# A change to a kernel

A Trainium2 kernel in raw Bass. Each change is traced through the code before it is run; then its result is given, and at the end why.

## The inputs

The reference program's inputs, by name, type and shape:

~~~text
L0_attn_x: float32 [8, 512, 128]
L0_attn_Wq: float32 [128, 1024]
L0_attn_bq: float32 [1024]
L0_attn_Wk: float32 [128, 64]
L0_attn_bk: float32 [64]
L0_attn_Wv: float32 [128, 64]
L0_attn_bv: float32 [64]
L0_attn_Wo: float32 [1024, 128]
L0_attn_bo: float32 [128]
L0_ffn_gate_w: float32 [128, 8]
L0_ffn_gate_b: float32 [8]
L0_ffn_w1: float32 [8, 128, 128]
L0_ffn_b1: float32 [8, 128]
L0_ffn_w2: float32 [8, 128, 128]
L0_ffn_b2: float32 [8, 128]
L0_ffn_w3: float32 [8, 128, 128]
L0_ffn_b3: float32 [8, 128]
~~~

## The kernel

This version passes the check below. Parts that the changes do not touch are left out, as marked.

~~~python
from contextlib import ExitStack
import concourse.bass as bass
from concourse import mybir
F32 = mybir.dt.float32
F32R = mybir.dt.float32r
ALU = mybir.AluOpType
ACT = mybir.ActivationFunctionType
AX = mybir.AxisListType
P = 128
EPS = 1e-5
def wait(engine, semaphore, value):
    if isinstance(value, int) and value <= 0:
        return
    engine.wait_ge(semaphore, value)
def at(start, count=1):
    return slice(start, start + count) if isinstance(start, int) else bass.ds(start, count)
def macaron_kernel(nc, x, Wq, bq, Wk, bk, Wv, bv, Wo, bo, gate_w, gate_b, w1, b1, w2, b2, w3, b3, out):
    B, S, D = x.shape
    E = gate_w.shape[1]
    DK = Wk.shape[1]
    H = Wq.shape[1] // DK
    TPB = S // P
    NT = B * TPB
    NCH = H * DK // P
    SLOT = 32
    GROUPS = B // TPB
    QUADS = H // TPB
# ... lines 28 to 30 left out
    NQ = B * QUADS
# ... lines 32 to 34 left out
    with ExitStack() as ctx:
# ... lines 36 to 50 left out
        R_B1, R_B2, R_B3, R_BQ, R_BO, R_BK, ROWS = 0, E, 2 * E, 3 * E, 3 * E + NCH, 3 * E + NCH + 1, 3 * E + NCH + 2
        bcol = sb("bcol", [P, ROWS])
        nb1 = sb("nb1", [P, E])
        nb3 = sb("nb3", [P, E])
# ... lines 55 to 57 left out
        stats = sb("stats", [P, NT, 6])
# ... lines 59 to 73 left out
        US = sb("sum_picksT", [P, 2, PAIRS, 2, S])
        picksT = US[:, 0, :, :, :].rearrange("p c h s -> p (c h s)").rearrange("p (u b t) -> p u b t", u=2, b=B)
        t1 = xn[:, :, :, :].rearrange("p u j d -> p u (j d)")
        t2 = sb("t2", [P, 2, S])
        VB = t2[:, 1, :].rearrange("p (j d) -> p j d", j=TPB)
        wraw = [picksT[:, 0, :, :].rearrange("p b t -> p (b t)"), picksT[:, 1, :, :].rearrange("p b t -> p (b t)"),
# ... lines 80 to 87 left out
        R = sb("R", [P, 3 * E, S], F32R)
        QH = [R[:, r:r + PAIRS, :] for r in (0, PAIRS, 14, 16)]
        QL = [R[:, r:r + PAIRS, :] for r in (2 * PAIRS, 3 * PAIRS, 18, 20)]
        XA = R[:, 2 * TPB:2 * TPB + 2, :]
        KH = R[:, 2 * TPB + 2:2 * TPB + 4, :]
# ... lines 93 to 102 left out
        OT = sb("OT_xnT", [P, NCH, S])
# ... lines 104 to 123 left out
        MR = sb("MR", [P, 2, PAIRS, S], F32R)
        xh = R[:, 0:E, :]
        xl = R[:, E:2 * E, :]
# ... lines 127 to 129 left out
        h2h, h2l = (R[:, 2 * E + 2 * k:2 * E + 2 * k + 2, :] for k in range(2, 4))
# ... lines 131 to 141 left out
        s_wl = sem("weights_low")
# ... lines 143 to 145 left out
        s_gb = sem("gate_bias_loaded")
# ... lines 147 to 150 left out
        s_bc = sem("bias_columns")
        s_nb = sem("negated_b1_b3")
        s_stats = sem("token_stats")
# ... lines 154 to 156 left out
        def ffn_sems(f):
            names = ("xn_done", "xn_transposed", "xnT_ready", "logits_done", "lgs_rows", "largest", "gate_exp", "sum_inverted",
                     "probs_ready", "probs_transposed", "probs_taken", "wtk_ready", "picks_transposed", "wT_ready",
                     "ind_taken", "wsum_done", "wd_written", "l1_done", "l2_done", "l3_done", "relu2_done", "l3_drained",
# ... lines 161 to 163 left out
        F = [ffn_sems(0), ffn_sems(1)]
        s_wb = [sem(f"wb_loaded{e}") for e in range(E)]
        s_choice = sem("gate_chain")
        s_b2m, s_b2 = sem("W2_b1_product"), sem("b2_shifted")
# ... lines 168 to 187 left out
        def ring_table():
            uses, drained_by = {}, []
            def use(name, *drains):
                assert name not in uses
                uses[name] = len(drained_by)
                drained_by.append(drains)
# ... lines 194 to 200 left out
        use0, slot0, wait_drained0 = ring_table()
        use, slot, wait_drained = ring_table()
# ... lines 203 to 234 left out
        def full_steps(g):
            b, i = g // QUADS, g % QUADS
            steps = ["q", "q2"] if g % 2 == 0 and g + 2 < NQ else []
# ... lines 238 to 250 left out
            return len([step for step in full_steps(g) if step not in ("turn", "weigh", "gate1")]) > 0
# ... lines 252 to 278 left out
        for g in range(1, NQ):
# ... lines 280 to 282 left out
            for what in full_steps(g):
# ... lines 284 to 293 left out
                elif what == "first_turns":
                    use("first_turns", (F[1]["x_low"], 2))
# ... lines 296 to 304 left out
        TAIL = {0: [("reciprocals", NQ - 1), ("turn", 2), ("normal", 3)],
                1: [("turn", 3), ("normal", 4)],
                2: [("scale", NQ - 1), ("turn", 4), ("normal", 5)],
                3: [("out", B - 1), ("turn", 5), ("logits", 4), ("normal", 6)],
                4: [("turn", 6), ("logits", 5)],
                5: [("moments", 8), ("logits", 6), ("root", 8)],
                6: [("invert", 8), ("normal", 7)],
                7: [("turn", 7)],
                8: [("logits", 7), ("largest", 1), ("exp", 1)],
                9: [("invert_sum", 1), ("probs", 1)],
                10: [("turn_probs", 1), ("choose", 0)],
# ... lines 316 to 334 stand in the diff
            else:
                steps = []
# ... lines 337 to 345 stand in the diff
            return b + 1 if f else b + 1 - TPB
        UNIT_USES = {"layer1": lambda f, u: [(F[f]["h1_ready"], u + 1)], "layer2": lambda f, u: [(F[f]["relu2_done"], 2 * u + 2)],
                     "layer3": lambda f, u: [(F[f]["l3_drained"], u + 1)], "sums": lambda f, g: [(s_sz, NQ)],
                     "turn": lambda f, b: [(F[f]["x_high"], b + 1)],
                     "logits": lambda f, b: [(F[f]["lgs_rows"], rows_count(f, b))],
# ... lines 351 to 363 stand in the diff
                use0((kind, arg), *UNIT_USES[kind](0, arg))
        for kind, arg in unit_steps(1):
            if kind in UNIT_USES:
                use(("late", kind, arg), *UNIT_USES[kind](1, arg))
        def unit_pair(f, kind, arg):
            return ring[slot(("late", kind, arg)) if f else slot0((kind, arg))]
        def wait_unit(engine, f, kind, arg):
            if f:
                wait_drained(engine, ("late", kind, arg))
            else:
                wait_drained0(engine, (kind, arg))
        def expert_pair(f, layer, u):
# ... lines 376 to 381 stand in the diff
                 slice(NT // 2, NT - TPB), slice(NT - TPB, NT)]
        BY_POOL = ((1, 2, 3, 4), (1, 4))
        def by_dve(f):
            return [b for b in range(B) if b not in BY_POOL[f]]
        def copied(f, b):
            return len(BY_POOL[0]) * f + BY_POOL[f].index(b) + 1
        @block.sync
        def _(sp):
            def load_x(b):
                sp.dma_start(xs[:, TPB * b:TPB * (b + 1), :], x[b].rearrange("(p j) d -> p j d", p=P)).then_inc(s_x[b], 16)
            def load_split(k):
                src = Wq if k == 3 else (w1, w2, w3)[k].rearrange("e d o -> d e o")
                dst = wraw[k] if k == 3 else wraw[k].rearrange("p (e o) -> p e o", e=E)
# ... lines 395 to 404 left out
            for b in range(TPB, B):
# ... lines 406 to 416 left out
            def send_weights(f, g, turned):
                s = F[f]
                sp.wait_ge(s["wT_ready"], g + 1)
# ... lines 420 to 450 left out
            def place_max_row(g):
                wait(sp, s_mt, g + 2)
# ... lines 453 to 455 left out
            def spread_sums(g):
                wait(sp, s_sz, g + 1)
                wait(sp, s_rc, g)
# ... lines 459 to 461 left out
            def send_reciprocals(g):
                wait(sp, s_rc, g + 1)
                sp.dma_start(rzd[g % 2].rearrange("u c (q r) -> (u c q) r", q=16), rc).then_inc(s_rzd, 16)
                wait(sp, s_rzd, 16 * (g + 1))
                wait(sp, s_sc, g - 1)
# ... lines 467 to 469 left out
            def attention():
                sp.wait_ge(s_wl, 4)
# ... lines 472 to 492 left out
            sp.wait_ge(s_out, 16 * B)
        @block.gpsimd
        def _(pool):
# ... lines 496 to 499 left out
            def add_exp(g, c):
                for t in range(1, TPB):
                    pool.wait_ge(s_exp, UNITS * g + TPB * c + t + 1)
                    if t == 1:
                        wait(pool, s_sf, g - 1)
# ... lines 505 to 508 left out
                    pool.tensor_tensor(US[:, g % 2, c, :, :], first, PU[:, TPB * c + t, :, :], ALU.add).then_inc(s_ua, 1)
            def xa_low(b):
                pool.wait_ge(s_xtd, b + 1)
                pool.wait_ge(s_xah, b + 1)
                pool.tensor_tensor(XA[:, 1, :], xaT, XA[:, 0, :].bitcast(F32), ALU.subtract).then_inc(s_xal, 1)
            def q_rest(g):
                for c in range(PAIRS):
                    pool.wait_ge(s_qc, PAIRS * g + c + 1)
                    pool.wait_ge(s_qh, PAIRS * g + c + 1)
                    pool.tensor_tensor(QL[g % len(QL)][:, c, :], q_whole(g)[:, c, :], QH[g % len(QH)][:, c, :].bitcast(F32), ALU.subtract
                                       ).then_inc(s_ql, 1)
            def add_bias(b):
# ... lines 521 to 524 left out
                pool.tensor_tensor(xb, xb, wTs[:, :].unsqueeze(1).to_broadcast([P, TPB, D]), ALU.add).then_inc(s_xb, 1)
            def weight_low(k):
# ... lines 527 to 529 left out
                pool.tensor_tensor(lo, wraw[k], hi.bitcast(F32), ALU.subtract).then_inc(s_wl, 1)
            def x_low(f, b):
                s = F[f]
                pool.wait_ge(s["x_high"], b + 1)
                pool.tensor_tensor(xl[:, b, :], xnT(f, b), xh[:, b, :].bitcast(F32), ALU.subtract).then_inc(s["x_low"], 1)
            def minus_ones():
                pool.memset(NEG[:, :].bitcast(F32), 0.0).then_inc(s_neg, 1)
                for par in range(2):
                    pool.wait_ge(s_neg, par + 1)
                    pool.memset(NEG[DK * par:DK * par + 1, :].bitcast(F32), -1.0).then_inc(s_neg, 1)
# ... lines 540 to 549 stand in the diff
                split2(0, 0)
            def split2(f, u):
                s, (high, low) = F[f], h2_of(u)
                for k in range(1 if u >= NU - 2 else 2):
                    pool.wait_ge(s["h2_high"], 2 * u + k + 1)
                    pool.tensor_tensor(low[:, k, :], t2[:, k, :], high[:, k, :].bitcast(F32), ALU.subtract
                                       ).then_inc(s["h2_ready"], 1)
            def units(f):
                for stage, arg in unit_steps(f):
                    if stage == "layer2":
                        split2(f, arg)
                    elif stage == "turn":
                        x_low(f, arg)
            def add_update(f, b):
                pool.wait_ge(s_uc, copied(f, b))
                xb = xs[:, TPB * b:TPB * (b + 1), :].rearrange("p j d -> p (j d)")
                pool.tensor_tensor(xb, xb, wb1[:, b - 1, :], ALU.add).then_inc(s_u, 1)
# ... lines 567 to 590 left out
        def _(pe):
            def warm(bank, count):
                for _ in range(count):
                    pe.transpose(bank[:, 0:P], ident[:, :], ident[:, :])
# ... lines 595 to 597 left out
            pe.transpose(head_pair("rows")[:, 0, 0:ROWS], brow[:, :], ident[0:ROWS, 0:ROWS]).then_inc(s_bt, 1)
            def product(pair, layer, e, high, low, low_ready=None):
# ... lines 600 to 603 left out
                for k in range(2):
                    if low_ready is not None:
                        pe.wait_ge(*low_ready(k))
                    mm = pe.matmul(pair[:, k, :], whi[:, layer, e, :], low[:, k, :], start=False, stop=True)
                return mm
            def layer1(f, u):
                s, p, e = F[f], u // E, u % E
                pe.wait_ge(s["x_low"], 2 * (p + 1))
                pe.wait_ge(s_wl, 1)
                wait_unit(pe, f, "layer1", u)
                product(expert_pair(f, 1, u), 0, e, xh[:, 2 * p:2 * p + 2, :], xl[:, 2 * p:2 * p + 2, :]).then_inc(s["l1_done"], 1)
            def layer2(f, u):
                s = F[f]
                pe.wait_ge(s["h1_high"], u + 1)
                pe.wait_ge(s_wl, 2)
                wait_unit(pe, f, "layer2", u)
                pair, e = expert_pair(f, 2, u), u % E
                for k in range(2):
# ... lines 622 to 624 left out
                    pe.matmul(pair[:, k, :], whi[:, 1, e, :], h1l[u % 2][:, k, :], start=False, stop=True).then_inc(s["l2_done"], 1)
            def layer3(f, u):
# ... lines 627 to 630 left out
                pe.wait_ge(s["h2_high"], 2 * u + 2)
                pe.wait_ge(s_wl, 3)
                wait_unit(pe, f, "layer3", u)
                if u == NU - 2:
                    product(expert_pair(f, 3, u), 2, u % E, h2h, h2l, lambda k: (s["h2_tail"], 1) if k else (s["h2_ready"], 2 * u + 1)
                            ).then_inc(s["l3_done"], 1)
                    return
                product(expert_pair(f, 3, u), 2, u % E, h2h, h2l, lambda k: (s["h2_ready"], 2 * u + k + 1)).then_inc(s["l3_done"], 1)
            def last_layer3(f, u):
# ... lines 640 to 643 left out
                for k in range(2):
                    pe.wait_ge(s["h2_high"], 2 * u + k + 1)
# ... lines 646 to 649 left out
                    else:
                        pe.wait_ge(s["h2_ready"], 2 * (NU - 1))
                    pe.matmul(pair[:, k, :], whi[:, 2, e, :], low[:, k, :], start=False, stop=True).then_inc(s["l3_done"], 1)
# ... lines 653 to 656 left out
            def logits(f, b, bank):
# ... lines 658 to 660 left out
            def turn_probs(f, g, bank):
# ... lines 662 to 664 left out
            def turn_weights(f, g, bank):
                s = F[f]
                pe.wait_ge(s["wtk_ready"], g + 1)
                pe.transpose(bank, wtk[:, g, :, :].rearrange("p e t -> p (e t)"), ident[:, :]).then_inc(s["picks_transposed"], 1)
            def turn_indicators(bank):
                for g in range(GROUPS):
                    mm = pe.transpose(bank[:, P * g:P * (g + 1)], ind[:, TPB * TPB * g:TPB * TPB * (g + 1), :].rearrange("p t e -> p (t e)"),
                                      ident[:, :])
                return mm
            def head():
                warm(turned_bank(2), 8)
                for b in range(TPB):
                    if b % 2 == 0:
                        wait_drained0(pe, ("turns", b))
                    turn_x(0, b, turned_bank(b))
                pe.wait_ge(s_gb, 16 * (1 + TPB))
# ... lines 681 to 699 stand in the diff
                    mm = pe.transpose(bank[:, P * k:P * (k + 1)], columns(k), ident[:, :])
                return mm
            def early_gate(g, n):
                s = F[1]
                wait_drained(pe, ("gate", g, n))
                for kind, b in EARLY[g, n]:
                    bank = early_bank(g, n, kind)
                    if kind == "logits":
# ... lines 708 to 712 left out
                    elif kind == "probs":
                        pe.wait_ge(s["probs_ready"], 1)
                        turn(bank, lambda k: GW[1][0]["prs"][:, P * k:P * (k + 1)]).then_inc(s["probs_transposed"], 1)
                    else:
                        turn_weights(1, 0, bank[:, 0:P])
# ... lines 718 to 721 left out
                    pe.wait_ge(s["xn_done"], b + 1)
                    turn(ring[slot("first_turns")][:, b, :], lambda k: xn[:, b, k, :]).then_inc(s["xn_transposed"], 1)
            def units(f):
                s = F[f]
                for stage, arg in unit_steps(f):
                    if stage == "layer1":
                        layer1(f, arg)
                    elif stage == "layer2":
# ... lines 730 to 735 stand in the diff
                        if stage == "sums":
                            sums(arg, bank)
                        elif stage == "turn":
                            turn_x(f, arg, bank)
                        elif stage == "logits":
                            logits(f, arg, bank)
                        elif stage == "out":
                            out_proj(arg, bank)
                        elif stage == "turn_probs":
                            turn_probs(f, arg, bank)
                        elif stage == "picks":
                            turn_weights(f, arg, bank[:, 0:P])
# ... lines 748 to 750 left out
            def update(f):
                s = F[f]
                warm(expert_pair(f, 2, NU - 1)[:, 0, :], 14 if f else 10)
# ... lines 754 to 756 left out
                for b in range(B - 2 if f == 0 else B):
                    apply_update(f, b)
            def apply_update(f, b):
# ... lines 760 to 767 left out
                rows = slice(SLOT * (b % TPB), SLOT * (b % TPB + 1))
                pe.matmul(bank[:, :], indT[rows, b // TPB, :], VB[rows].rearrange("p j d -> p (j d)"), start=True, stop=True,
                          tile_position=(rows.start, 0)).then_inc(s["update_done"], 1)
            def x_turn(b, bank):
                pe.wait_ge(s_axn, b + 1)
                for j in range(TPB):
                    mm = pe.transpose(bank[:, P * j:P * (j + 1)], xn[:, 0, j, :], ident[:, :])
                mm.then_inc(s_xt, 1)
# ... lines 776 to 778 left out
            def v_proj(b, bank):
                for j in range(TPB):
                    mm = pe.matmul(bank[:, DK * j:DK * (j + 1)], xaT[:, P * j:P * (j + 1)], wvs[:, :], start=True, stop=True)
                mm.then_inc(s_vf, 1)
# ... lines 783 to 794 left out
            def scores_for_max(g, u):
# ... lines 796 to 802 left out
                for par in range(2):
                    rows = slice(DK * par, DK * (par + 1))
                    mm = pe.matmul(banks[:, par, :], QH[g % len(QH)][rows, c, P * j:P * (j + 1)], KH[rows, g // QUADS % 2, :],
                                   start=True, stop=True)
                mm.then_inc(s_s, 1)
            def scores(g, u):
# ... lines 809 to 831 left out
                for par, rows in both:
                    mm = pe.matmul(banks[:, par, :], less[rows, :], MR[rows, g % 2, c, :], start=False, stop=True)
                mm.then_inc(s_st, 1)
            def sums(g, bank):
                pe.wait_ge(s_ua, (TPB - 1) * PAIRS * (g + 1))
                for par in range(2):
                    for c in range(PAIRS):
                        row = SLOT * (PAIRS * par + c)
                        mm = pe.matmul(bank[row:row + SLOT, :], ones[:, 0:SLOT], US[:, g % 2, c, par, :], start=True, stop=True,
                                       tile_position=(0, row))
                mm.then_inc(s_sf, 1)
# ... lines 843 to 853 left out
            def weigh(g, c, t):
# ... lines 855 to 857 left out
                for row in range(0, P, SLOT):
                    par, d = row // DK, row % DK
                    mm = pe.matmul(weigh_bank(g, c)[row:row + SLOT, :], Vn[:, g // QUADS % 2, t, d:d + SLOT],
                                   PU[:, TPB * c + t, par, :], start=(t == 0), stop=(t == TPB - 1), tile_position=(0, row))
                mm.then_inc(s_pv, 1)
            def out_proj(b, bank):
# ... lines 864 to 866 left out
                for j in range(TPB):
                    tokens = slice(P * j, P * (j + 1))
                    for c in range(NCH):
                        mm = pe.matmul(bank[:, tokens], OT[:, c, tokens], wos[:, c, :], start=(c == 0), stop=(c == NCH - 1))
                mm.then_inc(s_op, 1)
            def attention():
# ... lines 873 to 879 left out
                pe.wait_ge(s_wl, 4)
                pe.wait_ge(s_uc, copied(0, 3))
                for what, g, u in first_order():
# ... lines 883 to 897 left out
                    else:
# ... lines 899 to 903 left out
                        elif (g, u) == (0, 2):
                            pe.wait_ge(F[0]["x_updated"], by_dve(0).index(B - 1) + 1)
# ... lines 906 to 909 left out
                for g in range(1, NQ):
# ... lines 911 to 916 left out
                    for step in full_steps(g):
                        if step == "q":
                            q_proj(g + 2)
                        elif step == "q2":
                            q_proj(g + 3)
                            if i == 2 and b + 1 < B:
# ... lines 923 to 947 left out
                                k_proj(b + 1, misc_bank(g, "k"))
                            if turns_x(g):
                                x_turn(b + 1, misc_bank(g, "x_turn"))
            head()
            units(0)
            update(0)
            attention()
            units(1)
# ... lines 956 to 961 stand in the diff
                if u == NU - 1:
                    for k in range(2):
                        act.wait_ge(s["l2_done"], 2 * u + k + 1)
                        if k:
                            act.wait_ge(s["h2_tail"], 1)
                        else:
                            act.wait_ge(s["h2_ready"], 2 * (u - 1) + 1)
                        act.activation(t2[:, k, :], expert_pair(f, 2, u)[:, k, :], ACT.Relu, bias=bcol[:, e:e + 1]
                                       ).then_inc(s["relu2_done"], 1)
                        act.wait_ge(s["relu2_done"], 2 * u + k + 1)
# ... lines 972 to 984 stand in the diff
            def exp_again():
                act.activation(gst[:, 1, 3:4], epsb[:, 0:1], ACT.Exp, scale=-1.0)
            def root(k):
                act.wait_ge(s_var, k + 1)
                act.activation(std[:, PARTS[k]], mv[:, PARTS[k], 1], ACT.Sqrt, bias=epsb[:, 0:1]).then_inc(s_std, 1)
            def take_x(f, b, bank):
                s = F[f]
                act.wait_ge(s["xn_transposed"], b + 1)
                act.copy(xnT(f, b), bank).then_inc(s["xnT_ready"], 1)
                act.copy(xh[:, b, :], bank).then_inc(s["x_high"], 1)
            def scaled_probs(f, g):
                s, prs = F[f], GW[f][g]["prs"]
                act.wait_ge(s["sum_inverted"], g + 1)
                act.activation(prs, prs, ACT.Identity, scale=gst[:, g, 2:3]).then_inc(s["probs_ready"], 1)
            def head():
                s = F[0]
                for r, a in ((R_B1, b1), (R_B2, b2), (R_B3, b3), (R_BQ, bq.rearrange("(c p) -> c p", p=P)),
                             (R_BO, bo.rearrange("(c p) -> c p", p=P))):
                    act.dma_start(brow[r:r + a.shape[0], :], a).then_inc(s_rows, 16)
                for c in range(2):
                    act.dma_start(brow[R_BK:R_BK + 1, DK * c:DK * (c + 1)], bk.rearrange("(c p) -> c p", p=DK)).then_inc(s_rows, 16)
                root(0)
# ... lines 1007 to 1016 stand in the diff
                def x_high(b):
# ... lines 1018 to 1041 stand in the diff
                act.activation(GW[f][b // TPB]["lgs"][rows, :], bank[rows, :], ACT.Identity, bias=gbc[rows, 0:1]).then_inc(s["lgs_rows"], 1)
            def gate_exp(f, g):
                s = F[f]
                act.wait_ge(s["largest"], g + 1)
                act.activation(GW[f][g]["prs"], GW[f][g]["lgs"], ACT.Exp, bias=gst[:, g, 0:1], accum_out=gst[:, g, 1:2]
                               ).then_inc(s["gate_exp"], 1)
            def attention_normal(b):
                act.wait_ge(s_nmr, 2 if b == 0 else 3 if b < 3 else 4)
                wait(act, s_xt, b)
                if b == B - 1:
                    act.wait_ge(s_et, TPB - 1)
                normal(b, s_axn, 0)
            def normal(b, done, home=None):
                for j in range(TPB):
                    t = TPB * b + j
                    ins = act.activation(xn[:, b % 2 if home is None else home, j, :], xs[:, t, :], ACT.Identity, bias=nmr[:, t:t + 1], scale=rstd[:, t:t + 1])
                ins.then_inc(done, 1)
            def early_normal(b):
                act.wait_ge(s_nmr, 5)
                if b < 2:
                    act.wait_ge(s_vf, B - 1)
                else:
                    act.wait_ge(s_et, b - 1)
                normal(b, s_en)
            def first_normals():
                act.wait_ge(s_vf, B)
                act.wait_ge(s_nmr, 5)
                for b in range(2):
                    normal(b, F[1]["xn_done"])
            def early_gate(g, n):
                s = F[1]
                for kind, b in EARLY.get((g, n), []):
                    bank = early_bank(g, n, kind)
                    if kind == "logits":
                        logit_rows(1, b, bank)
                    elif kind == "turn":
                        act.wait_ge(s_et, b + 1)
                        act.copy(exT, bank).then_inc(s_ex, 1)
                    elif kind == "picks":
                        act.wait_ge(s["picks_transposed"], 1)
                        act.wait_ge(s_xb, B)
                        act.copy(GW[1][0]["wT"], bank[:, 0:P]).then_inc(s["wT_ready"], 1)
            def units(f):
                s = F[f]
                moments_of = {2: 5, 3: 5, 7: 7} if f else {b: 1 for b in range(TPB, B)}
                for stage, arg in unit_steps(f):
# ... lines 1088 to 1091 left out
                    elif stage == "normal":
                        act.wait_ge(s_nmr, moments_of.get(arg, 6))
                        wait(act, s["xn_transposed"], arg - 1)
                        normal(arg, s["xn_done"])
                    elif stage == "turn":
                        if f:
                            act.wait_ge(s_sf, NQ)
                            if arg >= TPB + 2:
                                act.wait_ge(s["x_low"], arg - TPB + 1)
# ... lines 1101 to 1109 left out
                    elif stage == "picks":
                        bank = unit_pair(f, stage, arg)[:, 0, :]
                        act.wait_ge(s["picks_transposed"], 3)
                        act.copy(GW[f][1]["wT"], bank[:, 0:P]).then_inc(s["wT_ready"], 1)
                        act.copy(indT.rearrange("p g t -> p (g t)"), bank[:, P:3 * P]).then_inc(s["ind_taken"], 1)
            def x_turned(b, bank):
                act.wait_ge(s_xt, b + 1)
                act.copy(xaT, bank).then_inc(s_xtd, 1)
                act.copy(XA[:, 0, :], bank).then_inc(s_xah, 1)
            def k_high(b, bank):
                act.wait_ge(s_kf, b + 1)
                act.activation(KH[:, b % 2, :], bank, ACT.Identity, bias=bcol[:, R_BK:R_BK + 1]).then_inc(s_kh, 1)
# ... lines 1122 to 1132 left out
            def exponent(g, u):
# ... lines 1134 to 1141 left out
                act.activation(PU[:, u, :, :], ring[slot(("scores", g, u))][:, :, :], ACT.Exp, scale=SCALE).then_inc(s_exp, 1)
            def take_sums(g, bank):
                act.wait_ge(s_sf, g + 1)
                wait(act, s_zc, 16 * HPQ * g)
                act.copy(SZ[:, :], bank).then_inc(s_sz, 1)
            def take_pair(g, c):
                act.wait_ge(s_pv, UNITS * g + TPB * (c + 1))
                wait(act, s_sc, g - 1)
                act.copy(OZ[:, g % 2, c, :], weigh_bank(g, c)).then_inc(s_oz, 1)
            def copy_update(f, b):
                act.wait_ge(F[f]["update_done"], b + 1)
                act.copy(wb1[:, b - 1, :], update_banks[b % len(update_banks)][:, :]).then_inc(s_uc, 1)
            def attention():
                act.activation(gst[:, 1, 3:4], epsb[:, 0:1], ACT.Sqrt)
                copy_update(0, 1)
                act.activation(NEG4, ones[:, :], ACT.Identity, scale=-1.0).then_inc(s_neg4, 1)
# ... lines 1158 to 1170 left out
                for g in range(NQ):
# ... lines 1172 to 1184 left out
                    if g == NQ - 1:
                        for b2 in range(2):
                            act.wait_ge(F[1]["xn_transposed"], b2 + 1)
                            act.copy(xh[:, b2, :], ring[slot("first_turns")][:, b2, :]).then_inc(F[1]["x_high"], 1)
# ... lines 1189 to 1222 left out
        def _(dve):
            for t in (gws, gbc, vacc):
                ins = dve.memset(t[tuple(slice(None) for _ in t.shape)], 0.0)
            ins.then_inc(s_zero, 1)
# ... lines 1227 to 1231 left out
            def ln_link(ins):
                ln_count[0] += 1
                ins.then_inc(s_ln, 1)
                dve.wait_ge(s_ln, ln_count[0])
            def tile_stats(b):
                for j in range(TPB):
                    ins = dve.bn_stats(stats[:, at(TPB * b + j), :].rearrange("p o k -> p (o k)"),
                                       xs[:, at(TPB * b + j), :].rearrange("p o d -> p (o d)"))
                return ins
            def moments(k):
                for t in range(PARTS[k].start, PARTS[k].stop):
                    ins = dve.bn_aggr(mv[:, t, :], stats[:, t, :])
                ins.then_inc(s_var, 1)
            def split1_high(f, u):
                s, e = F[f], u % E
                dve.wait_ge(s["l1_done"], u + 1)
                wait(dve, s["l2_done"], 2 * (u - 1))
                dve.tensor_scalar(h1h[u % 2], expert_pair(f, 1, u)[:, :, :], nb1[:, e:e + 1], None, ALU.max).then_inc(s["h1_high"], 1)
            def split1_low(f, u):
                s, e = F[f], u % E
                z = expert_pair(f, 1, u)[:, :, :]
                dve.wait_ge(s["h1_high"], u + 1)
                dve.scalar_tensor_tensor(out=h1l[u % 2], in0=z, scalar=nb1[:, e:e + 1], in1=h1h[u % 2].bitcast(F32), op0=ALU.max,
                                         op1=ALU.subtract).then_inc(s["h1_ready"], 1)
            def split1(f, u):
                split1_high(f, u)
                split1_low(f, u)
            def split2_second(f, u):
                s, (high, low) = F[f], h2_of(u)
                dve.wait_ge(s["h2_high"], 2 * u + 2)
                dve.tensor_tensor(low[:, 1, :], t2[:, 1, :], high[:, 1, :].bitcast(F32), ALU.subtract).then_inc(s["h2_tail"], 1)
            def invert(k):
# ... lines 1264 to 1277 left out
            def head():
                s = F[0]
                for half in range(2):
                    for b in (2 * half, 2 * half + 1):
                        ins = stats_of(b)
                    ins.then_inc(s_stats, 1)
                    dve.wait_ge(s_stats, half + 1)
                    moments(half)
                for b in range(TPB):
                    if b % 2 == 0:
                        invert(b // 2)
                    wait(dve, s["xn_transposed"], b - 1)
                    for j in range(TPB):
                        t = TPB * b + j
                        ins = dve.tensor_scalar(xn[:, b % 2, j, :], xs[:, t, :], mean[:, t:t + 1], rstd[:, t:t + 1],
                                                ALU.subtract, ALU.mult)
# ... lines 1294 to 1317 stand in the diff
            def reduce3(f, u):
                s, p, e = F[f], u // E, u % E
                dve.wait_ge(s_wb[e], 16 * (B // 2 * f + p + 1))
                if u == NU - 1:
                    for k in range(2):
                        dve.wait_ge(s["l3_done"], u + k + 1)
                        z = expert_pair(f, 3, u)[:, k, :]
                        dve.scalar_tensor_tensor(out=z, in0=z, scalar=nb3[:, e:e + 1], in1=PU[:, e, k, :], op0=ALU.max,
                                                 op1=ALU.mult, accum_out=vacc[:, e, p + k:p + k + 1]).then_inc(s["l3_drained"], 1)
                    return
                dve.wait_ge(s["l3_done"], u + 1)
                z = expert_pair(f, 3, u)[:, :, :]
                dve.scalar_tensor_tensor(out=z, in0=z, scalar=nb3[:, e:e + 1], in1=PU[:, e, :, :], op0=ALU.max,
                                         op1=ALU.mult, accum_out=vacc[:, e, p:p + 1]).then_inc(s["l3_drained"], 1)
            chain = [0]
            def choice_link(ins):
                chain[0] += 1
                ins.then_inc(s_choice, 1)
                dve.wait_ge(s_choice, chain[0])
            def largest(f, g):
                s = F[f]
                dve.wait_ge(s["lgs_rows"], rows_count(f, TPB * g + TPB - 1))
                dve.tensor_reduce(gst[:, g, 0:1], GW[f][g]["lgs"], AX.X, ALU.max, negate=True).then_inc(s["largest"], 1)
            def inverted_sum(f, g):
                s = F[f]
                dve.wait_ge(s["gate_exp"], g + 1)
                dve.reciprocal(gst[:, g, 2:3], gst[:, g, 1:2]).then_inc(s["sum_inverted"], 1)
            def choose_first(f, banks):
# ... lines 1346 to 1352 left out
                choice_link(dve.scalar_tensor_tensor(out=tb, in0=oh1, scalar=-2.0, in1=pt, op0=ALU.mult, op1=ALU.add))
# ... lines 1354 to 1368 left out
            def choose_late(f, part, bank):
# ... lines 1370 to 1376 left out
                elif part == 1:
                    first_of_equals(ta, oh1)
                    choice_link(dve.scalar_tensor_tensor(out=tb, in0=oh1, scalar=-2.0, in1=pt, op0=ALU.mult, op1=ALU.add))
                elif part == 2:
                    largest_prob(tb, ta)
                else:
                    first_of_equals(ta, tb)
                    choice_link(dve.tensor_tensor(by_batch(ind[:, t, :]), by_column(oh1), by_column(tb), ALU.add))
                    dve.tensor_tensor(by_expert(wtk[:, 1, :, :]), by_batch(ind[:, t, :]), by_column(pt), ALU.mult).then_inc(s["wtk_ready"], 1)
            def units(f):
                s = F[f]
                for stage, arg in unit_steps(f):
                    if stage == "split":
                        if arg == 0:
                            dve.wait_ge(s["wd_written"], 16)
                        split1(f, arg)
# ... lines 1393 to 1399 stand in the diff
                    elif stage == "scale":
                        scale(arg)
                    elif stage == "out":
                        add_y(arg, unit_pair(f, stage, arg)[:, 0, :])
                        dve.wait_ge(s_ya, B)
                        tile_stats(arg).then_inc(s_stats, 1)
                    elif stage == "moments":
                        dve.wait_ge(s_stats, 9 if f else 3)
                        moments(arg)
                    elif stage == "invert":
                        invert(arg)
                    elif stage == "largest":
                        largest(f, arg)
                    elif stage == "invert_sum":
                        inverted_sum(f, arg)
                    elif stage == "choose":
                        choose_late(f, arg, unit_pair(f, "turn_probs", 1)[:, 0, :])
                    elif stage == "picks":
                        dve.wait_ge(s["picks_transposed"], 4)
                        dve.tensor_reduce(wsum[:, :], unit_pair(f, stage, arg)[:, 1, 0:NT * E].rearrange("p (g e t) -> p e g t", g=GROUPS, e=E),
                                          AX.XY, ALU.add).then_inc(s["wsum_done"], 1)
                        dve.wait_ge(s["wsum_done"], 1)
                        dve.scalar_tensor_tensor(out=hv[:, :], in0=bcol[:, R_B3:R_B3 + E], scalar=0.5, in1=wsum[:, :], op0=ALU.mult,
                                                 op1=ALU.mult).then_inc(s["hv_ready"], 1)
            def update(f):
                s = F[f]
                dve.wait_ge(s["l3_drained"], NU + 1)
                dve.tensor_reduce(vv[:, :], vacc[:, :, :], AX.X, ALU.add).then_inc(s["v_chain"], 1)
# ... lines 1428 to 1430 left out
                dve.scalar_tensor_tensor(out=vrep, in0=vv[:, :].unsqueeze(1).to_broadcast(tiles), scalar=0.5,
                                         in1=hv[:, :].unsqueeze(1).to_broadcast(tiles), op0=ALU.mult, op1=ALU.add).then_inc(s["v_ready"], 1)
# ... lines 1433 to 1439 left out
            def add_update(f, b):
                dve.wait_ge(F[f]["update_done"], b + 1)
                xb = xs[:, TPB * b:TPB * (b + 1), :].rearrange("p j d -> p (j d)")
                dve.tensor_tensor(xb, xb, update_banks[b % len(update_banks)][:, :], ALU.add).then_inc(F[f]["x_updated"], 1)
            def k_low(b, bank):
                dve.wait_ge(s_kh, b + 1)
                dve.scalar_tensor_tensor(out=KL[:, b % 2, :], in0=bank, scalar=bcol[:, R_BK:R_BK + 1],
                                         in1=KH[:, b % 2, :].bitcast(F32), op0=ALU.add, op1=ALU.subtract).then_inc(s_kl, 1)
            def v_bias(b, bank):
                dve.wait_ge(s_vf, b + 1)
                dve.tensor_tensor(Vn[:, b % 2], bank[:, 0:TPB * DK].rearrange("p (j d) -> p j d", j=TPB),
                                  bvb[:, :].unsqueeze(1).to_broadcast([P, TPB, DK]), ALU.add).then_inc(s_v, 1)
# ... lines 1452 to 1467 left out
            def max_turned(g, bank):
                dve.wait_ge(s_mf, g + 2)
                wait(dve, s_mrow, 32 * (g - 1))
                dve.tensor_copy(mT[0:2 * UNITS, :], bank[0:2 * UNITS, 0:P]).then_inc(s_mt, 1)
            def reciprocals(g):
                dve.wait_ge(s_zc, 16 * HPQ * (g + 1))
                wait(dve, s_rzd, 16 * g)
                dve.reciprocal(rc, zc).then_inc(s_rc, 1)
            def scale(g):
# ... lines 1477 to 1479 left out
                if i == 0:
                    wait(dve, s_op, g // QUADS)
                dve.tensor_tensor(OT[:, PAIRS * i:PAIRS * (i + 1), :], OZ[:, g % 2, :, :], rzb[:, g % 2, :, :], ALU.mult
                                  ).then_inc(s_sc, 1)
            def add_y(b, bank):
# ... lines 1485 to 1487 left out
                dve.tensor_tensor(xb, xb, bank.rearrange("p (j d) -> p j d", j=TPB), ALU.add).then_inc(s_ya, 1)
            def stats_of_y(b):
                dve.wait_ge(s_ya, b + 1)
                ins = tile_stats(b)
                if b in (TPB - 1, B - 2):
                    ins.then_inc(s_stats, 1)
            def attention():
                dve.wait_ge(F[0]["x_updated"], 1)
                tile_stats(0).then_inc(s_stats, 1)
                dve.wait_ge(s_stats, 4)
# ... lines 1498 to 1509 left out
                updated_stats(2).then_inc(s_stats, 1)
                dve.wait_ge(s_stats, 5)
# ... lines 1512 to 1522 left out
                for g in range(NQ):
# ... lines 1524 to 1540 left out
                    if g == 1:
                        for b2 in range(TPB - 1, B):
                            ins = updated_stats(b2)
                        ins.then_inc(s_stats, 1)
                    elif g == 3:
                        invert(5)
                    elif g == 2:
                        dve.wait_ge(s_stats, 6)
# ... lines 1549 to 1553 left out
                    if g == NQ - 1:
                        for b2 in range(2):
                            dve.wait_ge(F[1]["x_high"], b2 + 1)
                            dve.tensor_tensor(xl[:, b2, :], ring[slot("first_turns")][:, b2, :], xh[:, b2, :].bitcast(F32),
                                              ALU.subtract).then_inc(F[1]["x_low"], 1)
                    if g >= 2 and whole_array(g):
                        scale(g - 2)
                    if g == MOMENTS4:
                        dve.wait_ge(s_stats, 7)
# ... lines 1563 to 1565 left out
                    elif g == NQ - 1:
                        dve.wait_ge(s_stats, 8)
# ... lines 1568 to 1587 left out
def kernel(**inputs):
# ... lines 1589 to 1594 left out
    for name in _INS:
        a = _np.ascontiguousarray(inputs[name])
        arrays[f"in_{name}"] = a
        args.append(nc.dram_tensor(f"in_{name}", a.shape, _mybir.dt.from_np(a.dtype), kind="ExternalInput").ap())
    shape = inputs["L0_attn_x"].shape
    args.append(nc.dram_tensor("out_0", shape, _mybir.dt.float32, kind="ExternalOutput").ap())
# ... lines 1601 to 1603 left out
~~~

## The check

Each version is built for the chip and then run in the instruction-level simulator with its race detector on. The run must end, and the outputs must be finite and agree with the reference within bounds. A version can fail by a data race, a semaphore race, a deadlock, NaN or inf, wrong values, a read of memory that it has not written, or a refusal by the build. The simulator fills memory that was never written with NaN and refuses most reads of bytes that still belong to an earlier tile.

## Change 1, to the kernel above

~~~diff
--- before.py
+++ after.py
@@ -316,19 +316,21 @@
                 11: [("choose", 1), ("choose", 2)],
                 12: [("choose", 3)],
                 13: [("picks", 1)]}
-        GATE1 = {0: [("moments", 2), ("root", 2)],
-                 1: [("invert", 2), ("normal", 4)],
-                 2: [("turn", 4), ("normal", 5)],
-                 3: [("turn", 5), ("logits", 4), ("normal", 6)],
-                 4: [("turn", 6), ("logits", 5), ("normal", 7)],
-                 5: [("turn", 7), ("logits", 6)],
-                 6: [("logits", 7), ("largest", 1), ("exp", 1)],
-                 7: [("invert_sum", 1), ("probs", 1)],
-                 8: [("turn_probs", 1), ("choose", 0)],
-                 9: [("choose", 1)],
-                 10: [("choose", 2)],
-                 11: [("choose", 3)],
-                 12: [("picks", 1)]}
+        GATE1 = {0: [("stats", 4)],
+                 1: [("stats", 5), ("stats", 6)],
+                 2: [("stats", 7), ("moments", 2), ("root", 2)],
+                 3: [("invert", 2), ("normal", 4)],
+                 4: [("turn", 4), ("normal", 5)],
+                 5: [("turn", 5), ("logits", 4), ("normal", 6)],
+                 6: [("turn", 6), ("logits", 5), ("normal", 7)],
+                 7: [("turn", 7), ("logits", 6)],
+                 8: [("logits", 7), ("largest", 1), ("exp", 1)],
+                 9: [("invert_sum", 1), ("probs", 1)],
+                 10: [("turn_probs", 1), ("choose", 0)],
+                 11: [("choose", 1)],
+                 12: [("choose", 2)],
+                 13: [("choose", 3)],
+                 14: [("picks", 1)]}
         def unit_steps(f):
             if f:
                 steps = [("layer1", 0), ("split", 0), ("sums", NQ - 1), ("normal", 2), ("layer1", 1), ("split", 1), ("layer2", 0)]
@@ -337,9 +339,15 @@
             for u in range(NU):
                 if u + 2 < NU:
                     steps += [("layer1", u + 2), ("split", u + 2)]
+                if f == 0 and u == 0:
+                    steps.append(("first_weights", 0))
+                if f == 0 and u == 1:
+                    steps.append(("reduce", 0))
                 if u + 1 < NU:
                     steps.append(("layer2", u + 1))
                 steps.append(("layer3", u))
+                if f or u:
+                    steps.append(("reduce", u))
                 steps += (TAIL if f else GATE1).get(u, [])
             return steps
         def rows_count(f, b):
@@ -351,13 +359,13 @@
                      "out": lambda f, b: [(s_ya, B)],
                      "turn_probs": lambda f, g: [(F[f]["probs_taken"], 1)],
                      "picks": lambda f, g: [(F[f]["wT_ready"], 2), (F[f]["ind_taken"], 1), (F[f]["wsum_done"], 1)]}
-        use0("rows", (s_bc, 1), (s_b2, 1))
-        for b in range(0, TPB, 2):
-            use0(("turns", b), (F[0]["x_high"], b + 2))
-        use0("logits", (F[0]["gate_exp"], 1))
+        use0("rows", (s_bc, 1))
+        use0(("turns", 0), (F[0]["x_high"], 2), (F[0]["x_low"], 2))
+        use0(("turns", 2), (F[0]["x_high"], TPB))
+        use0("logits", (F[0]["gate_exp"], 1), (s_b2, 1))
         use0(("layer1", 0), (F[0]["h1_ready"], 1))
+        use0(("turn_probs", 0), (F[0]["wT_ready"], 1))
         use0(("layer1", 1), (F[0]["h1_ready"], 2))
-        use0(("turn_probs", 0), (F[0]["wT_ready"], 1))
         use0(("layer2", 0), (F[0]["relu2_done"], 2))
         for kind, arg in unit_steps(0):
             if kind in UNIT_USES:
@@ -376,6 +384,7 @@
             return unit_pair(f, f"layer{layer}", u)
         def head_pair(name):
             return ring[slot0(name)]
+        b2_bank = head_pair("logits")[:, 1, E:2 * E]
         def turned_bank(b):
             return head_pair(("turns", b - b % 2))[:, b % 2, :]
         PARTS = [slice(0, 2 * TPB), slice(2 * TPB, NT // 2), slice(NT // 2, NT), slice(0, TPB), slice(TPB, 3 * TPB), slice(3 * TPB, NT), slice(0, NT // 2),
@@ -540,10 +549,9 @@
                 pool.wait_ge(s_neg, 3)
             def head():
                 pool.wait_ge(F[0]["xn_done"], TPB)
-                x_low(0, 0)
-                x_low(0, 1)
                 weight_low(0)
                 weight_low(1)
+                pool.wait_ge(F[0]["x_low"], 2)
                 x_low(0, 2)
                 x_low(0, 3)
                 weight_low(2)
@@ -681,19 +689,16 @@
                 wait_drained0(pe, "logits")
                 for b in range(TPB):
                     logits(0, b, head_pair("logits")[:, 0, :])
+                layer1(0, 0)
                 pe.wait_ge(s_w[1], 16)
                 pe.wait_ge(s_bc, 1)
                 for e in range(E):
-                    mm = pe.matmul(head_pair("rows")[:, 1, e:e + 1], wraw[1][:, P * e:P * (e + 1)], bcol[:, R_B1 + e:R_B1 + e + 1],
+                    mm = pe.matmul(b2_bank[:, e:e + 1], wraw[1][:, P * e:P * (e + 1)], bcol[:, R_B1 + e:R_B1 + e + 1],
                                    start=True, stop=True)
                 mm.then_inc(s_b2m, 1)
-                layer1(0, 0)
                 wait_drained0(pe, ("turn_probs", 0))
                 turn_probs(0, 0, head_pair(("turn_probs", 0))[:, 0, :])
                 layer1(0, 1)
-                wait_drained0(pe, ("layer2", 0))
-                warm(head_pair(("layer2", 0))[:, 0, :], 20)
-                turn_weights(0, 0, head_pair(("turn_probs", 0))[:, 1, 3 * P:4 * P])
                 layer2(0, 0)
             def turn(bank, columns):
                 for k in range(TPB):
@@ -730,6 +735,8 @@
                         layer2(f, arg)
                     elif stage == "layer3":
                         layer3(f, arg)
+                    elif stage == "first_weights":
+                        turn_weights(f, 0, head_pair(("turn_probs", 0))[:, 1, 3 * P:4 * P])
                     elif stage in UNIT_USES:
                         wait_unit(pe, f, stage, arg)
                         bank, other = (unit_pair(f, stage, arg)[:, k, :] for k in range(2))
@@ -956,6 +963,16 @@
             update(1)
         @block.scalar
         def _(act):
+            def relu2_half(f, u, k):
+                s = F[f]
+                e = R_B2 + u % E
+                act.wait_ge(s["l2_done"], 2 * u + k + 1)
+                wait(act, s["h2_ready"], 2 * (u - 1) + k + 1)
+                act.activation(t2[:, k, :], expert_pair(f, 2, u)[:, k, :], ACT.Relu, bias=bcol[:, e:e + 1]
+                               ).then_inc(s["relu2_done"], 1)
+                wait(act, s["l3_done"], u)
+                act.wait_ge(s["relu2_done"], 2 * u + k + 1)
+                act.copy(h2h[:, k, :], t2[:, k, :]).then_inc(s["h2_high"], 1)
             def relu2(f, u):
                 s = F[f]
                 e = R_B2 + u % E
@@ -972,13 +989,7 @@
                         act.copy(h2_of(u)[0][:, k, :], t2[:, k, :]).then_inc(s["h2_high"], 1)
                     return
                 for k in range(2):
-                    act.wait_ge(s["l2_done"], 2 * u + k + 1)
-                    wait(act, s["h2_ready"], 2 * (u - 1) + k + 1)
-                    act.activation(t2[:, k, :], expert_pair(f, 2, u)[:, k, :], ACT.Relu, bias=bcol[:, e:e + 1]
-                                   ).then_inc(s["relu2_done"], 1)
-                    wait(act, s["l3_done"], u)
-                    act.wait_ge(s["relu2_done"], 2 * u + k + 1)
-                    act.copy(h2h[:, k, :], t2[:, k, :]).then_inc(s["h2_high"], 1)
+                    relu2_half(f, u, k)
             def weight_high(k):
                 act.wait_ge(s_w[k], 16)
                 act.copy(wqhi[:, :] if k == 3 else whi[:, k, :, :].rearrange("p e o -> p (e o)"), wraw[k]).then_inc(s_wh, 1)
@@ -1007,10 +1018,8 @@
                 act.wait_ge(s_bt, 1)
                 act.copy(bcol[:, :], head_pair("rows")[:, 0, 0:ROWS]).then_inc(s_bc, 1)
                 root(1)
+                weight_high(0)
                 exp_again()
-                act.wait_ge(s_bc, 1)
-                act.activation(nb1[:, :], bcol[:, R_B1:R_B1 + E], ACT.Identity, scale=-1.0).then_inc(s_nb, 1)
-                act.activation(nb3[:, :], bcol[:, R_B3:R_B3 + E], ACT.Identity, scale=-1.0).then_inc(s_nb, 1)
                 def x_turned(b):
                     act.wait_ge(s["xn_transposed"], b + 1)
                     act.copy(xnT(0, b), turned_bank(b)).then_inc(s["xnT_ready"], 1)
@@ -1018,24 +1027,27 @@
                     act.copy(xh[:, b, :], turned_bank(b)).then_inc(s["x_high"], 1)
                 x_turned(0)
                 x_turned(1)
+                x_turned(2)
                 x_high(0)
-                x_turned(2)
+                x_turned(3)
                 x_high(1)
-                x_turned(3)
-                weight_high(0)
+                act.wait_ge(s_bc, 1)
+                act.activation(nb1[:, :], bcol[:, R_B1:R_B1 + E], ACT.Identity, scale=-1.0).then_inc(s_nb, 1)
+                act.activation(nb3[:, :], bcol[:, R_B3:R_B3 + E], ACT.Identity, scale=-1.0).then_inc(s_nb, 1)
+                weight_high(1)
                 x_high(2)
-                x_high(3)
-                weight_high(1)
                 act.wait_ge(s["largest"], 1)
                 act.activation(GW[0][0]["prs"], head_pair("logits")[:, 0, :], ACT.Exp, bias=gst[:, 0, 0:1], accum_out=gst[:, 0, 1:2]
                                ).then_inc(s["gate_exp"], 1)
+                x_high(3)
                 scaled_probs(0, 0)
                 weight_high(2)
+                act.wait_ge(s_b2, 1)
+                act.wait_ge(s_wl, 3)
+                relu2_half(0, 0, 0)
                 act.wait_ge(s["picks_transposed"], 1)
                 act.copy(GW[0][0]["wT"], head_pair(("turn_probs", 0))[:, 1, 3 * P:4 * P]).then_inc(s["wT_ready"], 1)
-                act.wait_ge(s_b2, 1)
-                act.wait_ge(s_wl, 3)
-                relu2(0, 0)
+                relu2_half(0, 0, 1)
             def logit_rows(f, b, bank):
                 s, rows = F[f], slice(SLOT * (b % TPB), SLOT * (b % TPB + 1))
                 act.wait_ge(s["logits_done"], b + 1)
@@ -1294,24 +1306,24 @@
                     ins.then_inc(s["xn_done"], 1)
                 dve.wait_ge(s_id, 1)
                 dve.tensor_reduce(mask[:, :], ident[:, :].rearrange("p (b j e) -> p j b e", b=TPB, j=TPB), AX.XY, ALU.add).then_inc(s_mask, 1)
+                for b in range(2):
+                    dve.wait_ge(s["x_high"], b + 1)
+                    dve.tensor_tensor(xl[:, b, :], turned_bank(b), xh[:, b, :].bitcast(F32), ALU.subtract).then_inc(s["x_low"], 1)
                 dve.wait_ge(s["logits_done"], TPB)
                 dve.wait_ge(s_gb, 16 * (1 + TPB))
                 logit, peak = head_pair("logits")[:, 0, :], head_pair("logits")[:, 1, 0:1]
                 choice_link(dve.tensor_reduce(peak, logit, AX.X, ALU.max))
                 choice_link(dve.tensor_scalar(peak, peak, gbc[:, 0:1], -1.0, ALU.add, ALU.mult))
                 dve.tensor_scalar(gst[:, 0, 0:1], peak, gbc[:, 0:1], None, ALU.add).then_inc(s["largest"], 1)
-                stats_of(TPB)
+                dve.wait_ge(s_nb, 2)
+                split1_high(0, 0)
                 inverted_sum(0, 0)
+                split1_low(0, 0)
                 dve.wait_ge(s_b2m, 1)
-                dve.tensor_tensor(bcol[:, R_B2:R_B2 + E], bcol[:, R_B2:R_B2 + E], head_pair("rows")[:, 1, 0:E], ALU.add
+                dve.tensor_tensor(bcol[:, R_B2:R_B2 + E], bcol[:, R_B2:R_B2 + E], b2_bank, ALU.add
                                   ).then_inc(s_b2, 1)
                 choose_first(0, head_pair(("turn_probs", 0)))
-                dve.wait_ge(s_nb, 2)
-                split1(0, 0)
                 split1(0, 1)
-                for b in range(TPB + 1, B - 1):
-                    stats_of(b)
-                stats_of(B - 1).then_inc(s_stats, 1)
             def stats_of(b):
                 dve.wait_ge(s_x[b], 16)
                 return tile_stats(b)
@@ -1393,7 +1405,12 @@
                     elif stage == "layer3":
                         if arg >= NU - 2:
                             split2_second(f, arg)
+                    elif stage == "reduce":
                         reduce3(f, arg)
+                    elif stage == "stats":
+                        ins = stats_of(arg)
+                        if arg == B - 1:
+                            ins.then_inc(s_stats, 1)
                     elif stage == "reciprocals":
                         scale(arg - 1)
                         reciprocals(arg)
~~~

### Trace

1. Hunks in order.
- GATE1: adds "stats" 4 to 7 at u = 0..2 and shifts the other steps two units later.
- unit_steps: adds "first_weights" at u = 0 and a "reduce" stage, with ("reduce", 0) deferred to u = 1 for f = 0.
- use0 table: "rows" loses its s_b2 drain, "logits" gains it, ("turns", 0) gains x_low 2, and ("turn_probs", 0) moves before ("layer1", 1).
- b2_bank: `head_pair("logits")[:, 1, E:2 * E]`.
- Pool head: drops x_low(0, 0) and x_low(0, 1), waits for x_low 2.
- PE head: layer1(0, 0) precedes the b2 matmuls, which write b2_bank; warm and turn_weights leave.
- PE units: the "first_weights" stage.
- ACT: relu2_half is factored out and the head reordered.
- DVE head: x_low 0 and 1 read from PSUM, split1(0, 0) split in two, stats removed.
- DVE units: "reduce" and "stats".

2. Shapes. The tables give B = 8, TPB = 4, so S = 512 and each pair half is one 2 KiB bank. From `p, e = u // E, u % E` with four pairs and E = 8 (xh holds B batches in E rows), NU = 32, so GATE1 key 14 is reached. The ring length and the body of wait_drained are left out; the scores pairs and other banks suggest three or four pairs.

3. Do the new DVE reads of turned_bank(b) collide with ACT? The Trainium skill, "PSUM — Partial Sum Buffer", states that two engines on one bank and quadrant collide, reads against reads included. For b = 0, DVE waits x_high 1, raised by `x_high(0)`, ACT's last read of bank (turns 0, half 0). For b = 1 it waits x_high 2, raised by the last ACT read of half 1. x_turned(0) and x_turned(1) precede both on the ACT queue. Both reads follow ACT's. The slot's next user waits on x_low 2. On the semaphore, Pool's `pool.wait_ge(F[0]["x_low"], 2)` keeps increments 3 and 4 behind DVE's 1 and 2.

4. Does b2_bank collide with peak? Both lie in bank 1 of the logits pair: peak at column 0, b2_bank at columns 8 to 15. DVE writes and reads peak in three instructions ending with "largest". PE's b2 matmuls follow layer1(0, 0), which waits x_low 2, s_wl 1 and the drain of its slot's earlier user, then s_w[1] and s_bc.
- x_low 2 is raised by DVE just before the peak work, so it does not put the peak work before the matmuls.
- logits_done is raised by PE before layer1(0, 0), so DVE's `tensor_reduce(peak, logit, ...)` can start while layer1 runs.
- s_wl 1 comes from Pool's weight_low(0), unrelated to peak.
- Slot indices: rows 0, turns0 1, turns2 2, logits 3, layer1-0 4. With four pairs, layer1-0 reuses rows, drained by s_bc 1. With three, it reuses turns0, drained by x_high 2 and x_low 2. With two, it reuses turns2, drained by x_high 4.

5. The two-pair case differs: x_high(3) on ACT now follows `act.wait_ge(s["largest"], 1)`, which would order peak before the b2 matmuls. With two pairs in the passing version, layer1-1 (index 5) would wait gate_exp and turn_probs (index 6) would reuse layer1-0, waiting h1_ready 1. DVE there raises h1_ready only after choose_first, which consumes turn_probs. That is a cycle, so the passing code has more than two pairs. With three pairs in the passing version, turn_probs reuses logits and layer2-0 (index 7) reuses layer1-0, followed by turn_weights. choose_first precedes split1(0, 0) without needing picks, so three is possible.

6. With three or four pairs, no printed wait puts PE's writes to b2_bank after DVE's "largest". In the other direction, DVE waits s_b2m only after split1_low(0, 0), well after its peak accesses. PE writes and DVE accesses to bank 1 of the logits pair are unordered, on all four quadrants. The bytes are disjoint, but the same page measures a collision for disjoint columns of one bank. The passing code kept the product in `head_pair("rows")[:, 1, ...]`, a bank DVE touched only after s_b2m. The timing is close: layer1 is a few 512-column matmuls, while the DVE chain is a 512-element reduce and two linked small instructions.

7. Values of b2. Each matmul has start=True and stop=True on its own column; clearing bits leaves data, so earlier columns and peak survive. DVE's add waits s_b2m 1. ACT's relu2_half waits s_b2 1. This part closes.

8. Deadlock, ring of three. turn_probs (5) reuses turns2: x_high 4, raised after gate_exp, which needs only "largest". layer1-1 (6) reuses logits: gate_exp and s_b2, raised before choose_first. layer2-0 (7) waits h1_ready 1, available. layer1-2 (8) reuses turn_probs and waits wT_ready 1, which needs picks_transposed from "first_weights", issued on PE after layer1(0, 2). That is a cycle, if the ring has three pairs.

9. Ring of four. turn_probs (5) reuses turns0, layer1-1 (6) turns2, layer2-0 (7) logits, layer1-2 (8) layer1-0, needing h1_ready 1. layer2-1 (9) reuses turn_probs, needing wT_ready 1, and "first_weights" stands directly before it. The placement fits four pairs exactly, which is all eight banks; but weigh_bank and update_banks may alias them. With four pairs: ACT's relu2_half(0, 0, 0) needs l2_done 1 from the head, then picks_transposed 1, which PE gives after layer1(0, 2) and wtk_ready 1 from choose_first. No cycle. The swap of uses in the diff keeps each reuse drained. The step 6 conflict stands in this case, with layer1-0 waiting only on s_bc.

10. Deferred reduce. Order for f = 0: layer1-2 (8), layer2-1 (9), layer3-0 (10), layer1-3 (11), reduce 0, layer2-2 (12), layer3-1 (13), layer1-4 (14). Index 14 waits l3_drained 1; DVE gives reduce 0 after split 3 and before split 4. reduce 0 then reduce 1 keep the counts 1, 2 in order. s_wb needs wT_ready, already raised. For f = 1 "reduce" directly follows "layer3", as before.

11. Stats. stats_of(7) raises s_stats to 3 at u = 2, and "moments" waits 3 immediately after. stats_of(4) to (6) precede it on the FIFO DVE queue, as the earlier chain did. PE and ACT treat "stats" as no stage, since it is absent from UNIT_USES and the printed branches.

12. Moved ACT lines. nb1 and nb3 are written after s_bc; DVE waits s_nb 2 before split1_high(0, 0). They read columns R_B1 and R_B3, disjoint from DVE's R_B2 update. x_high(2) and (3) read banks already waited on by x_turned. The gate Exp reads logits bank 0 after "largest". split1_high waits l1_done 1.

13. Weighing. The deadlock of step 8 needs a ring of three, which the placement of "first_weights" argues against. The unordered PE writes and DVE accesses in logits bank 1 hold on the printed lines for a ring of four, and they come first in the head. An unseen wait could close them, and a detector working by bytes would miss them. The forecast is a PSUM bank conflict.

Verdict before the run: it fails with a data race (chance of passing: 30 in 100).

### Result

The version failed with a data race.

~~~text
PsumBankConflict: PSUM bank conflict (core 0): PE WRITE(ring0) and the earlier DVE WRITE(ring0) both use PSUM bank 1, partitions 0-31, and nothing orders them: the earlier instruction is DVE instruction #67 and engine PE is only synchronized with DVE instructions through #66.
Prior Instruction I-12289 : DVE TensorReduce wait:S[gate_bias_loaded]>=80 out=[dt.float32@ring0_set+512:[[1024, 128], [1, 1]]] in=[dt.float32@ring0_set:[[1024, 128], [1, 512]]] op=AluOpType.max axis=AxisListType.X  update:S[gate_chain]++1
Current Instruction I-1729 :  PE Matmult wait:S[bias_columns]>=1 out=[dt.float32@ring0_set+520:[[1024, 128], [1, 1]]] in=[dt.float32@bcol_set:[[34, 128], [1, 1]], dt.float32@sum_picksT_set+1024:[[4096, 128], [1, 128]]] start_tensor_calc=True stop_tensor_calc=True tile_size=(128, 128) tile_position=(0, 0) 
~~~

## Trying a fix

Step 6 found it: the Matmult into `b2_bank` (ring0, +520) is unordered with the TensorReduce into `peak` (+512). PE must wait for "largest". Logits, index 3, in ring0 likely means three pairs, so step 8's cycle needs "first_weights" before layer1(0, 2).

~~~diff
--- before.py
+++ after.py
@@ -338,8 +338,8 @@
                 steps = []
             for u in range(NU):
+                if f == 0 and u == 0:
+                    steps.append(("first_weights", 0))
                 if u + 2 < NU:
                     steps += [("layer1", u + 2), ("split", u + 2)]
-                if f == 0 and u == 0:
-                    steps.append(("first_weights", 0))
                 if f == 0 and u == 1:
                     steps.append(("reduce", 0))
@@ -691,4 +691,5 @@
                     logits(0, b, head_pair("logits")[:, 0, :])
                 layer1(0, 0)
+                pe.wait_ge(F[0]["largest"], 1)
                 pe.wait_ge(s_w[1], 16)
                 pe.wait_ge(s_bc, 1)
~~~

"largest" 1 is raised by DVE's last access to `peak`, and it needs only logits and gate bias, both ahead of the new wait. The weight transpose needs choose_first, which needs nothing from layer1(0, 2); ACT can then raise wT_ready 1 for the slot's reuse, with three pairs or four. The left-out ring and gate lines remain the main risk, since the first message may have hidden another fault. Chance of passing: 80 in 100.

The patched version passed the check.

The run confirms that both edits together pass; the patched version was not run on a chip. The `"largest"` wait cures the conflict. Moving "first_weights" guesses at the left-out ring and body of choose_first, and no run tested it alone. The forecast's "likely means three pairs" does not hold if `wait_drained0` waits for the earlier use of the same slot, as the trace assumes: the passing version would then deadlock with three pairs, as shown below. With four pairs step 9 finds no cycle, so the move orders more than the fault needs. It puts the `wtk_ready` wait ahead of layer1(0, 2), giving up that layer1's freedom to precede it. The forecast's "needs only logits and gate bias" is false: `dve.wait_ge(s["x_high"], b + 1)` also stands ahead, harmlessly.

## Why change 1 failed

The deciding rule comes from the Trainium skill, "PSUM — Partial Sum Buffer": two engines may not use one bank and quadrant at once, even on disjoint columns. In the passing kernel the product went to `head_pair("rows")[:, 1, e:e + 1]`, a bank whose first printed DVE access follows `dve.wait_ge(s_b2m, 1)`.

A chip would be harmed whenever the two overlap in time: the page reports a collision error and mostly dropped VectorE writes (not run here).

The trace in hindsight. Steps 4 and 6 decided it and hold. The ring length rested on left-out lines. Step 5 ends with "so three is possible", which is false on the trace's own reading of the ring. In the passing version with three pairs, logits (use 3) reuses rows (use 0), so PE waits for `s_b2` before the logits. DVE raises `s_b2` only after `s_b2m`, and PE raises `s_b2m` only after the logits, which is a cycle. Two pairs are excluded by step 5, and eight banks hold at most four, so the ring has four. The logits pair in ring0 then means that the slots are not counted from ring0. Step 8's cycle is conditional on a ring of three and does not arise. The body of `wait_drained0` is left out, so this rests on that reading, and neither run tests it. The first result settles two doubts of step 13: no unseen wait closes the conflict, and the detector works by bank.

To carry over. When a change moves a matmul output into spare columns of a PSUM bank that another engine already uses, check that every two accesses by different engines to the same bank and quadrant are ordered, one way or the other, by a wait or a chain of waits. Disjoint columns give no protection.
